# A change to a kernel

A Trainium2 kernel in raw Bass for eight cores. Each change is traced through the code before it is run; then its result is given, and at the end why.

## The inputs

From the reference program:

~~~python
kernel_name = 'mk_decoder_preln_d1_seqx_r4_e43b97'
~~~

The reference program's inputs, by name, type and shape, before any split over the cores:

~~~text
x: float32 [16, 112, 512]
ctx_2048: float32 [16, 375, 512]
mask_BxS2_ik0: int32 [16, 375]
L0_attn_Wq: float32 [512, 512]
L0_attn_Wk: float32 [512, 512]
L0_attn_Wv: float32 [512, 512]
L0_attn_Wo: float32 [512, 512]
L0_attn_Wdown: float32 [32, 32]
L0_attn_Wup: float32 [32, 32]
L0_xattn_Wq: float32 [512, 512]
L0_xattn_bq: float32 [512]
L0_xattn_Wk: float32 [512, 512]
L0_xattn_bk: float32 [512]
L0_xattn_Wv: float32 [512, 512]
L0_xattn_bv: float32 [512]
L0_xattn_Wo: float32 [512, 512]
L0_xattn_bo: float32 [512]
L0_xattn_ln_gamma: float32 [512]
L0_xattn_ln_beta: float32 [512]
L0_xattn_residual_scale: float32 []
L0_ffn_W1: float32 [2048, 512]
L0_ffn_W2: float32 [512, 2048]
L0_ffn_W3: float32 [2048, 512]
~~~

## The kernel

This version passes the check below. Parts that the changes do not touch are left out, as marked.

~~~python
import math
from contextlib import ExitStack
import concourse.bass as bass
from concourse import mybir
F32 = mybir.dt.float32
F32R = mybir.dt.float32r
I32 = mybir.dt.int32
ALU = mybir.AluOpType
ACT = mybir.ActivationFunctionType
AX_X = mybir.AxisListType.X
CORES = 8
B, T, D = 16, 112, 512
NB = B // CORES
S = 375
H, DH = 16, 32
F = 2048
P = 128
KC = D // P
HQ = P // DH
PT = NB * T
QT = HQ * T
KT = 3
KP = S // KT
SE = S + 1
EPS = 1e-5
SCALE = float(DH) ** -0.5
CLIP = 50.0
TOP, BOTTOM = math.exp(CLIP), math.exp(-CLIP)
HC = 256
CHUNKS = F // HC
FT = F // P
HSCALE = float(F) ** -0.5
W2T = 4
PIECES = FT // W2T
UNITS = NB * KC
TS = 4
HSLOTS = 6
GROUP = FT // 2
FFN_STEPS = [("rows", 0), ("rows", 1), ("turn", 0), ("rows", 2), ("turn", 1), ("had", 0), ("had", 1), ("rows", 3), ("turn", 2),
# ... lines 40 to 42 left out
HIDDEN_ORDER = [f for step, n in FFN_STEPS for f in ((2 * n, 2 * n + 1) if step == "turn" else (n,) if step == "up" else ())]
FFN_SPLITS = {("had", 1): "g0", ("had", 3): "g1", ("had", 7): "f6", ("had", 8): "f7", ("had", 12): "g2", ("had", 14): "g3"}
FFN_SPLITS_LO = {("had", 1): "g0", ("up", 8): "g1", ("up", 10): "f6", ("up", 11): "f7", ("up", 14): "g2", ("down", 0): "g3"}
FLY_AFTER = {("up", 9): (3, 4), ("up", 11): (7, 4), ("up", 12): (7, 8), ("up", 15): (11, 4)}
GROUP_AFTER = {("up", 13): 0}
CROSS_SPLITS = {0: ("f1", (0,)), 1: ("f1", (1,)), 2: ("f2", (0,)), 4: ("f2", (1,))}
SLOT = {"wk": 0, "wq": 1, "wv": 2, "ctx0": 0, "xk": 4, "ctx1": 1, "xv": 5, "wo": 3, "xq": 4, "xo": 0,
        "f0": 3, "f1": 1, "f2": 5, "f3": 4, "f4": 2, "f5": 0, "g0": 3, "g1": 1, "f6": 5, "f7": 4, "g2": 2, "g3": 0}
SPLITS = list(SLOT)
STAGED = [n for n in SPLITS if n not in ("wv", "ctx0")]
def on_pool(name, half):
    return name[0] in "fg" and half == 1
def hi_count(name, half):
    return 2 * SPLITS.index(name) + half + 1
def lo_count(name, half):
    done = [(n, h) for n in SPLITS for h in range(2) if on_pool(n, h) == on_pool(name, half)]
    return done.index((name, half)) + 1
def f32(ap):
    return ap.bitcast(F32)
def three_pass(pe, out, w, m, start, stop):
    pe.matmul(out, w[0], m[0], start=start, stop=False)
    pe.matmul(out, w[0], m[1], start=False, stop=False)
    return pe.matmul(out, w[1], m[0], start=False, stop=stop)
def both(pair, *index):
    return [part[index] for part in pair]
SEMS = ("zeroed kbd_zeroed consts_done w2_step rows_ready rsilu_done rhf_done turned ident_in diag_in had_in small_in wide_in bo_in "
        "stats_done aggr_done veps_done rstd_done xn_done xt_ready xt_hi_done xt_lo_done "
        "folds_ready folds_done had_done split_hi split_lo pool_lo "
        "k_ready kbd_hi_done kbd_lo_done q_ready qraw_done qf_ready q_hi_done q_lo_done v_ready v_done "
        "ck_ready ck_done cv_ready cv_done "
        "sc_ready mx_done bias_done exp_done rtotal_done norm_done pt_ready pt_done av_ready oraw_done "
        "of_ready ot_hi_done ot_lo_done y1_ready x1_done "
# ... lines 75 to 78 left out
def build(nc, dram):
    with ExitStack() as scope:
        home = {}
        cursor = [nc.sbuf_base]
        def sb(name, shape, dt=F32):
            home[name] = -(-cursor[0] // 32) * 32
            cursor[0] = home[name] + 4 * math.prod(shape[1:])
            return nc.alloc_sbuf_tensor_at(name, shape, dt, offset=home[name])
        def over(name, first, shape, dt=F32):
            return nc.alloc_sbuf_tensor_at(name, shape, dt, offset=home[first])
        def sem(name):
            return scope.enter_context(nc.semaphore(name))
        s = {n: sem(n) for n in SEMS}
        x_in = [sem(f"x_in_{j}") for j in range(NB)]
        arrived = {(n, h): sem(f"in_{n}_{h}") for n in SPLITS for h in range(2)}
        slots = [[sb(f"slot{n}_{part}", [P, KC * D], F32R) for part in ("hi", "lo")] for n in range(6)]
        raw = [sb(f"raw{n}", [P, KC * D]) for n in range(2)]
        x = sb("x", [T, NB, D])
        xn_rows = sb("xn", [P, NB * D])
        xn = xn_rows[0:T, :].rearrange("t (j d) -> t j d", j=NB)
        xt = [sb(f"xt_{part}", [P, KC, PT], F32R) for part in ("hi", "lo")]
        bd = [sb(f"bd_{part}", [P, KC, NB, HQ, T], F32R) for part in ("hi", "lo")]
        hs = [sb(f"hs_{part}", [P, KC * SE], F32R) for part in ("hi", "lo")]
        keys = over("keys", "hs_hi", [P, NB * KC * SE])
        cross = over("cross", "bd_hi", [P, KC * PT + 2 * NB * QT])
        k2 = keys[:].rearrange("p (j c s) -> p j c s", j=NB, c=KC)
        q2 = cross[:, 0:KC * PT].rearrange("p (c n) -> p c n", c=KC)
        work = sb("work", [P, 7680])
        ident = sb("ident", [P, P])
        had = sb("had", [P, P], F32R)
# ... lines 109 to 121 left out
        mx, bias = sb("mx", [T, KC, HQ]), sb("bias", [T, KC, HQ])
        total, rtotal = sb("total", [T, 2, HQ]), sb("rtotal", [T, 2, HQ])
        fence = sb("fence", [1, 1])
        bank = [scope.enter_context(nc.psum_tensor(f"bank{n}", [P, 512], F32)) for n in range(8)]
        down_bd, up_bd, had_raw = work[:, 0:P], work[:, P:2 * P], work[:, 2 * P:3 * P]
# ... lines 127 to 130 left out
        pt = work[0:T, 1920:1920 + 2 * QT].rearrange("t (b n) -> t b n", b=2)
# ... lines 132 to 139 left out
        at = FT * PT - NB * TS * HC
        rows_h = work[0:T, at:at + NB * TS * HC].rearrange("t (i n) -> t i n", n=HC)
        hsplit = [part[:, 0:HSLOTS * PT].rearrange("p (b t) -> p b t", b=HSLOTS) for part in hs]
        hid = [part[:].rearrange("p c j h t -> p (c j h t)").rearrange("p (f t) -> p f t", f=FT) for part in bd]
        def weight(name):
            return [part[:].rearrange("p (c d) -> p c d", c=KC) for part in slots[SLOT[name]]]
        def context(n):
            return [part[:, 0:KC * SE].rearrange("p (c s) -> p c s", c=KC) for part in slots[SLOT[f"ctx{n}"]]]
        QUERY_BANK = (4, 5, 6, 7)
        def out_bank(j, pair):
            return bank[4 + 2 * j + pair]
        GATE_BANK, UP_BANK = (2, 3), (0, 1)
# ... lines 152 to 154 left out
        def source(name):
            return {"wv": wv_raw, "ctx0": ctx0_raw}.get(name) if name in ("wv", "ctx0") else raw[STAGED.index(name) % 2][:]
# ... lines 157 to 163 left out
            return [src] + [part[:, r] for part in slots[SLOT[name]]]
        def slot_free(eng, name):
            for sem_name, value in {
                    "ctx0": (("k_ready", 2),), "ctx1": (("q_ready", 2),), "xq": (("ck_ready", 8),), "xo": (("cv_ready", 3),),
                    "f0": (("y1_ready", 2),), "f1": (("cv_ready", 6),), "f2": (("cv_ready", 6),), "f3": (("cq_ready", KC),),
                    "f4": (("x1_done", 1),), "f5": (("y2_ready", 2),), "g0": (("rows_ready", TS + 1),), "g1": (("rows_ready", TS + 2),),
                    "f6": (("rows_ready", TS + 3),), "f7": (("rows_ready", TS + 4),), "g2": (("up_ready", 2),), "g3": (("up_ready", 4),),
            }.get(name, ()):
                eng.wait_ge(s[sem_name], value)
        GROUP_STEPS = 2 * (2 * 2 + 1)
# ... lines 174 to 177 left out
        def _(sp):
            def load(name):
                before = STAGED[STAGED.index(name) - 2] if name in STAGED[2:] else None
                for half in range(2):
                    if before and before[0] == "g" and half == 1:
                        sp.wait_ge(s["w2_step"], 2 * int(before[1]) + 2)
                    elif before:
                        for h in range(2) if before[:3] == "ctx" or name[:3] == "ctx" else (half,):
                            sp.wait_ge(s["pool_lo" if on_pool(before, h) else "split_lo"], lo_count(before, h))
                    if name[:3] == "ctx":
                        n = KC * S // 2
                        dst = source(name)[:, half * n:(half + 1) * n]
                    elif name == "xo":
                        src = dram[name].rearrange("(h r) (m n) -> r h m n", h=HQ, m=KC)
                        dst = source(name).rearrange("p (h n) -> p h n", h=HQ)
                        hs_ = slice(2 * half, 2 * half + 2)
                        for mt in range(KC):
                            sp.dma_start(dst[DH * mt:DH * (mt + 1), hs_], src[:, hs_, mt]).then_inc(arrived[name, half], 16)
                        continue
                    else:
                        n = KC * D // 2
                        dst = source(name)[:, half * n:(half + 1) * n]
                    sp.dma_start(dst, dram[name][:, half * n:(half + 1) * n]).then_inc(arrived[name, half], 16)
            for j in range(NB):
                sp.dma_start(x[:, j], dram["x"][:, j]).then_inc(x_in[j], 16)
            sp.dma_start(ident[:], dram["ident"]).then_inc(s["ident_in"], 16)
            load("wk")
            load("wq")
            sp.wait_ge(s["zeroed"], 2)
            for g in range(HQ):
                r = slice(DH * g, DH * g + DH)
                sp.dma_start(down_bd[r, r], dram["wdown_t"]).then_inc(s["diag_in"], 16)
                sp.dma_start(up_bd[r, r], dram["wup"]).then_inc(s["diag_in"], 16)
            load("wv")
            load("ctx0")
            for dst, name in ((bq[:], "bq"), (bk[:], "bk"), (mask[:], "mask")):
                sp.dma_start(dst, dram[name]).then_inc(s["small_in"], 16)
            sp.dma_start(rs[:], dram["rs"].to_broadcast([P, 1])).then_inc(s["small_in"], 16)
            load("xk")
            sp.dma_start(had_raw, dram["had"]).then_inc(s["had_in"], 16)
            sp.dma_start(gamma, dram["gamma"].to_broadcast([T, D])).then_inc(s["wide_in"], 16)
            sp.dma_start(beta, dram["beta"].to_broadcast([T, D])).then_inc(s["wide_in"], 16)
            sp.dma_start(bv[:], dram["bv"].to_broadcast([KP, D])).then_inc(s["wide_in"], 16)
            for name in STAGED[3:]:
                load(name)
                if name == "xo":
                    sp.wait_ge(s["split_lo"], lo_count("ctx0", 1))
                    sp.dma_start(bo_row, dram["bo"]).then_inc(s["bo_in"], 16)
            for j in range(NB):
                sp.wait_ge(s["out_ready"], j + 1)
                sp.dma_start(dram["out"][j], x[:, j]).then_inc(s["out_done"], 16)
            sp.wait_ge(s["out_done"], 16 * NB)
        @block.gpsimd
        def _(pool):
            inverted = [0]
            def inverse_deviation(r, rows_):
                c = slice(rows_[0], rows_[-1] + 1)
                inverted[0] += 1
                pool.wait_ge(s["aggr_done"], NB * r + rows_[-1] + 1)
                pool.tensor_tensor(veps[:, c], mv[:, c, 1], eps[0:T, c], ALU.add).then_inc(s["veps_done"], 1)
                pool.wait_ge(s["veps_done"], inverted[0])
                pool.tensor_tensor(rstd[:, c], veps[:, c], minus_half[0:T, c], ALU.pow).then_inc(s["rstd_done"], 1)
            def normalise(u):
                pool.wait_ge(s["rtotal_done"], u + 1)
                pool.tensor_tensor(e[:, u % 2], e[:, u % 2], rtotal[:, u % 2].unsqueeze(2).to_broadcast([T, HQ, T]),
                                   ALU.mult).then_inc(s["norm_done"], 1)
# ... lines 244 to 252 left out
            def split_lo(name, parts=(0, 1)):
                pool.wait_ge(s["split_hi"], hi_count(name, 1))
                n = KC * D // 4
                r = slice(parts[0] * n, (parts[-1] + 1) * n)
                src, hi, lo = (a[:, r] for a in halves(name, 1))
                last = pool.tensor_tensor(lo, src, f32(hi), ALU.subtract)
                if parts[-1]:
                    last.then_inc(s["pool_lo"], 1)
# ... lines 261 to 269 left out
                pool.tensor_tensor(w2_diff[p % 2], a, b, ALU.subtract).then_inc(s["w2_step"], 1)
                pool.wait_ge(s["w2_step"], 2 * p + 1)
                pool.tensor_tensor(a, a, b, ALU.add).then_inc(s["w2_step"], 1)
            pool.memset(down_bd, 0.0).then_inc(s["zeroed"], 1)
            pool.memset(up_bd, 0.0).then_inc(s["zeroed"], 1)
            pool.memset(eps[:], EPS).then_inc(s["consts_done"], 1)
            pool.memset(minus_half[:], -0.5).then_inc(s["consts_done"], 1)
            pool.memset(ones[:], 1.0).then_inc(s["consts_done"], 1)
            pool.wait_ge(s["consts_done"], 3)
            for j in range(NB):
                inverse_deviation(0, (j,))
            for part in bd:
                pool.memset(f32(part[:]), 0.0).then_inc(s["kbd_zeroed"], 1)
            for u in range(UNITS):
                normalise(u)
            inverse_deviation(1, range(NB))
            pool.wait_ge(s["wide_in"], 48)
            pool.wait_ge(s["xn_done"], 4)
            for j in range(NB):
# ... lines 289 to 311 left out
        def _(pe):
            def split_ready(name, half=None):
                for h in range(2) if half is None else (half,):
                    pe.wait_ge(s["pool_lo" if on_pool(name, h) else "split_lo"], lo_count(name, h))
            def transpose_x(r, j, out):
                pe.wait_ge(s["xn_done"], NB * r + j + 1)
                for c in range(KC):
                    last = pe.transpose(out[:, c * T:(c + 1) * T], xn[:, j, c * P:(c + 1) * P], ident[0:T, 0:T])
                last.then_inc(s["xt_ready"], 1)
            def project(name, mts, out, ready, staged=False):
                w = weight(name)
                for o, mt in enumerate(mts):
                    for c in range(KC):
                        if staged and o == 0 and c % 2 == 0:
                            split_ready(name, c // 2)
                        last = three_pass(pe, out[:, o * PT:(o + 1) * PT], both(w, slice(None), c, slice(mt * P, (mt + 1) * P)),
                                          both(xt, slice(None), c), c == 0, c == KC - 1)
                last.then_inc(s[ready], 1)
            def rows(name, j, tokens, out, first=True):
                w = weight(name)
                for c in range(KC):
                    last = three_pass(pe, out, both(tokens, slice(None), c, slice(j * T, (j + 1) * T)), both(w, slice(None), c),
                                      first and c == 0, c == KC - 1)
                return last
            def context_keys(n, mt):
                w, ctx, out = weight("xk"), context(n), bank[4 + mt % 2]
                for c in range(KC):
                    last = three_pass(pe, out[:, 0:SE], both(w, slice(None), c, slice(mt * P, (mt + 1) * P)),
                                      both(ctx, slice(None), c), c == 0, c == KC - 1)
                last.then_inc(s["ck_ready"], 1)
            def context_values(n, kt, out, parts=range(KC)):
                w, ctx = weight("xv"), context(n)
                for c in parts:
                    last = three_pass(pe, out[0:KP, :], both(ctx, slice(None), c, slice(kt * KP, (kt + 1) * KP)),
                                      both(w, slice(None), c), c == 0, c == KC - 1)
                if KC - 1 in parts:
                    last.then_inc(s["cv_ready"], 1)
            def scores(u):
                j, mt = u // KC, u % KC
                if u >= 4:
                    pe.wait_ge(s["pt_done"], u - 3)
                three_pass(pe, bank[u % 4][0:T, 0:QT], both(xt, slice(None), mt, slice(j * T, (j + 1) * T)),
                           [part[:, mt, j].rearrange("p h t -> p (h t)") for part in bd], True, True).then_inc(s["sc_ready"], 1)
            def transpose_p(u):
                pe.wait_ge(s["norm_done"], u + 1)
                for h in range(HQ):
                    last = pe.transpose(bank[u % 4][0:T, h * T:(h + 1) * T], e[:, u % 2, h], ident[0:T, 0:T])
                last.then_inc(s["pt_ready"], 1)
            def attend(u):
                j, mt = u // KC, u % KC
                pe.wait_ge(s["pt_done"], u + 1)
                for h in range(HQ):
                    head = mt * HQ + h
                    last = pe.matmul(bank[6 + j][DH * h:DH * (h + 1), mt * T:(mt + 1) * T], v[:, j, head * DH:(head + 1) * DH],
                                     pt[:, u % 2, h * T:(h + 1) * T], start=True, stop=True)
                last.then_inc(s["av_ready"], 1)
            def fold_outputs(j):
                pe.wait_ge(s["oraw_done"], j + 1)
                pe.matmul(bank[6 + j][:, 0:QT], fold_v[:], oraw[:, j], start=True, stop=True).then_inc(s["of_ready"], 1)
            def self_output(j, out):
                pe.wait_ge(s["ot_lo_done"], j + 1)
                rows("wo", j, xt, out[0:T, :]).then_inc(s["y1_ready"], 1)
# ... lines 374 to 450 left out
            def down(f):
# ... lines 452 to 456 left out
                for j in range(NB):
                    last = three_pass(pe, bank[6 + j][0:T, :], both(hid, slice(None), f, slice(j * T, (j + 1) * T)),
                                      [part[:, at:at + D] for part in slots[SLOT[name]]], f == 0, f == FT - 1)
                    if f == FT - 1:
                        last.then_inc(s["y3_ready"], 1)
            pe.wait_ge(s["ident_in"], 16)
            for j in range(NB):
                transpose_x(0, j, bank[6 + j])
            pe.wait_ge(s["xt_lo_done"], 2)
            project("wk", (0, 1), bank[0], "k_ready", staged=True)
            project("wk", (2, 3), bank[1], "k_ready")
            pe.wait_ge(s["diag_in"], 16 * 2 * HQ)
            pe.matmul(bank[5][:, 0:P], down_bd, down_bd, start=True, stop=True)
            pe.matmul(bank[5][:, P:2 * P], down_bd, up_bd, start=True, stop=True).then_inc(s["folds_ready"], 1)
            project("wq", (0, 1), bank[2], "q_ready", staged=True)
            project("wq", (2, 3), bank[3], "q_ready")
            split_ready("wv")
            pe.wait_ge(s["folds_done"], 2)
            for j in range(NB):
                rows("wv", j, xt, bank[4 + j][0:T, :]).then_inc(s["v_ready"], 1)
            for half in range(2):
                pe.wait_ge(s["qraw_done"], half + 1)
                pe.matmul(bank[6 + half][:, 0:2 * PT], fold_q[:], qraw[:, 2 * half:2 * half + 2].rearrange("p c n -> p (c n)"),
                          start=True, stop=True).then_inc(s["qf_ready"], 1)
            split_ready("ctx0")
            split_ready("xk")
            pe.wait_ge(s["v_done"], 1)
            context_keys(0, 0)
            pe.wait_ge(s["kbd_lo_done"], KC)
            pe.wait_ge(s["qraw_done"], 2)
            for u in range(4):
                if u % 2 == 0:
                    pe.wait_ge(s["q_lo_done"], u // 2 + 1)
                scores(u)
            pe.wait_ge(s["v_done"], 2)
            context_keys(0, 1)
            pe.wait_ge(s["ck_done"], 1)
            context_keys(0, 2)
            for u in range(UNITS):
# ... lines 496 to 511 left out
                    pe.wait_ge(s["cv_done"], 1)
                    self_output(0, bank[4])
                attend(u)
                if u + 4 < UNITS:
                    scores(u + 4)
            pe.wait_ge(s["cv_done"], 2)
            context_values(0, 2, bank[5], (0,))
            fold_outputs(1)
# ... lines 520 to 570 left out
        def _(act):
            def split_hi(name, which=(0, 1)):
                for half in which:
                    if half == 0:
                        slot_free(act, name)
                    src, hi, _ = halves(name, half)
                    if name[0] == "g":
                        act.wait_ge(s["w2_step"], 2 * int(name[1]) + 2)
                    else:
                        act.wait_ge(arrived[name, half], 16 * KC if name == "xo" else 16)
                    act.activation(hi, src, ACT.Copy).then_inc(s["split_hi"], 1)
            def x_hi(r, j, src):
                act.wait_ge(s["xt_ready"], NB * r + j + 1)
                act.activation(xt[0][:, :, j * T:(j + 1) * T], src[:, 0:QT].rearrange("p (c t) -> p c t", c=KC),
                               ACT.Copy).then_inc(s["xt_hi_done"], 1)
            def diagonal_hi(mts, src, done):
                for o, mt in enumerate(mts):
                    for g in range(HQ):
                        r = slice(DH * g, DH * (g + 1))
                        dst, part = bd[0][r, mt, :, g], src[r, o * PT:(o + 1) * PT].rearrange("p (j t) -> p j t", j=NB)
                        last = act.activation(dst, part, ACT.Copy)
                    last.then_inc(s[done], 1)
            def context_keys(i):
                n, mt = i // KC, i % KC
                act.wait_ge(s["ck_ready"], i + 1)
                act.activation(k2[:, n, mt], bank[4 + mt % 2][:, 0:SE], ACT.Identity, bias=bk[:, mt:mt + 1]).then_inc(s["ck_done"], 1)
            def cross_query(mt):
                act.wait_ge(s["cq_ready"], mt + 1)
                act.activation(q2[:, mt], bank[QUERY_BANK[mt]][:, 0:PT], ACT.Identity, bias=bq[:, mt:mt + 1]).then_inc(s["q2_done"], 1)
            def exp(u):
                mt = u % KC
                act.wait_ge(s["bias_done"], u + 1)
                if u >= 2:
                    act.wait_ge(s["pt_ready"], u - 1)
                    act.wait_ge(s["rtotal_done"], u - 1)
                for h in range(HQ):
                    last = act.activation(e[:, u % 2, h], bank[u % 4][0:T, h * T:(h + 1) * T], ACT.Exp, bias=bias[:, mt, h:h + 1],
                                          scale=SCALE, accum_out=total[:, u % 2, h:h + 1])
                last.then_inc(s["exp_done"], 1)
            def pt_copy(u):
                act.wait_ge(s["pt_ready"], u + 1)
                if u >= 2:
                    act.wait_ge(s["av_ready"], u - 1)
                act.activation(pt[:, u % 2], bank[u % 4][0:T, 0:QT], ACT.Copy).then_inc(s["pt_done"], 1)
# ... lines 615 to 649 left out
            def hidden_hi(group):
                act.wait_ge(s["fly_step"], GROUP_STEPS * (group + 1))
                for f in range(group * GROUP, (group + 1) * GROUP, 2):
                    act.activation(hid[0][:, f:f + 2], fly[1][:, f:f + 2], ACT.Copy).then_inc(s["hid_hi_done"], 1)
            split_hi("wk", (0,))
            for j in range(NB):
                x_hi(0, j, bank[6 + j])
            split_hi("wk", (1,))
            split_hi("wq")
            split_hi("wv")
            act.wait_ge(s["kbd_zeroed"], 2)
            for half in range(2):
                act.wait_ge(s["k_ready"], half + 1)
                diagonal_hi((2 * half, 2 * half + 1), bank[half], "kbd_hi_done")
            for half in range(2):
                act.wait_ge(s["q_ready"], half + 1)
                act.activation(qraw[:, 2 * half:2 * half + 2].rearrange("p c n -> p (c n)"), bank[2 + half][:, 0:2 * PT],
                               ACT.Copy).then_inc(s["qraw_done"], 1)
            split_hi("ctx0")
            split_hi("xk")
            act.wait_ge(s["folds_done"], 2)
            act.wait_ge(s["had_done"], 1)
            for j in range(NB):
                act.wait_ge(s["v_ready"], j + 1)
                act.activation(v[:, j], bank[4 + j][0:T, :], ACT.Copy).then_inc(s["v_done"], 1)
            for half in range(2):
                act.wait_ge(s["qf_ready"], half + 1)
                act.activation(xt[0][:, 2 * half:2 * half + 2].rearrange("p c n -> p (c n)"), bank[6 + half][:, 0:2 * PT],
                               ACT.Copy).then_inc(s["q_hi_done"], 1)
            act.wait_ge(s["small_in"], 64)
            context_keys(0)
            exp(0)
# ... lines 682 to 740 left out
        def _(dve):
            def split_lo(name, which=(0, 1)):
                for half in which:
                    if not on_pool(name, half):
                        src, hi, lo = halves(name, half)
                        dve.wait_ge(s["split_hi"], hi_count(name, half))
                        dve.tensor_tensor(lo, src, f32(hi), ALU.subtract).then_inc(s["split_lo"], 1)
            def statistics(r, rows_):
                for j in rows_:
                    n = NB * r + j
                    dve.bn_stats(st[:, j], x[:, j]).then_inc(s["stats_done"], 1)
                dve.wait_ge(s["stats_done"], n + 1)
                dve.memset(fence[:], 0.0)
                for j in rows_:
                    dve.bn_aggr(mv[:, j], st[:, j]).then_inc(s["aggr_done"], 1)
            def apply(r, rows_, ready):
                dve.wait_ge(s["rstd_done"], ready)
                for j in rows_:
                    dve.tensor_scalar(xn[:, j], x[:, j], mv[:, j, 0:1], rstd[:, j:j + 1], ALU.subtract, ALU.mult).then_inc(s["xn_done"], 1)
            def x_lo(r, j, src):
                dve.wait_ge(s["xt_hi_done"], NB * r + j + 1)
                dve.tensor_tensor(xt[1][:, :, j * T:(j + 1) * T], src[:, 0:QT].rearrange("p (c t) -> p c t", c=KC),
                                  f32(xt[0][:, :, j * T:(j + 1) * T]), ALU.subtract).then_inc(s["xt_lo_done"], 1)
            def diagonal_lo(mts, src, hi_done, done):
                dve.wait_ge(s[hi_done], mts[-1] + 1)
                for o, mt in enumerate(mts):
                    for g in range(HQ):
                        r = slice(DH * g, DH * (g + 1))
                        hi, lo = bd[0][r, mt, :, g], bd[1][r, mt, :, g]
                        part = src[r, o * PT:(o + 1) * PT].rearrange("p (j t) -> p j t", j=NB)
                        last = dve.tensor_tensor(lo, part, f32(hi), ALU.subtract)
                    last.then_inc(s[done], 1)
            def context_values(i, src):
                dve.wait_ge(s["cv_ready"], i + 1)
                dve.tensor_tensor(v2[:, i // KT, i % KT], src[0:KP, :], bv[:], ALU.add).then_inc(s["cv_done"], 1)
            def maximum(u):
                mt = u % KC
                dve.wait_ge(s["sc_ready"], u + 1)
                if u >= 4:
                    dve.wait_ge(s["exp_done"], u - 3)
                dve.reduce_max(mx[:, mt], bank[u % 4][0:T, 0:QT].rearrange("t (h k) -> t h k", h=HQ), AX_X).then_inc(s["mx_done"], 1)
                dve.wait_ge(s["mx_done"], u + 1)
                dve.tensor_scalar(bias[:, mt], mx[:, mt], -SCALE, None, ALU.mult).then_inc(s["bias_done"], 1)
            def invert_total(u):
                dve.wait_ge(s["exp_done"], u + 1)
                if u >= 2:
                    dve.wait_ge(s["norm_done"], u - 1)
                dve.reciprocal(rtotal[:, u % 2], total[:, u % 2]).then_inc(s["rtotal_done"], 1)
# ... lines 789 to 833 left out
            def rows_hidden(i):
                dve.wait_ge(s["rsilu_done"], i + 1)
                dve.tensor_tensor(rows_h[:, i], gs[0:T, i % 2], bank[i % 4][0:T, HC:2 * HC], ALU.mult).then_inc(s["rhf_done"], 1)
# ... lines 837 to 867 left out
                statistics(0, (j,))
            for j in range(NB):
                apply(0, (j,), j + 1)
            split_lo("wk", (0,))
            for j in range(NB):
                x_lo(0, j, bank[6 + j])
            split_lo("wk", (1,))
            split_lo("wq")
            split_lo("wv")
            dve.wait_ge(s["folds_ready"], 1)
            dve.tensor_copy(fold_q[:], bank[5][:, 0:P]).then_inc(s["folds_done"], 1)
            dve.tensor_copy(fold_v[:], bank[5][:, P:2 * P]).then_inc(s["folds_done"], 1)
            for half in range(2):
                diagonal_lo((2 * half, 2 * half + 1), bank[half], "kbd_hi_done", "kbd_lo_done")
            split_lo("ctx0")
            split_lo("xk")
            dve.wait_ge(s["had_in"], 16)
            dve.tensor_copy(had[:], had_raw).then_inc(s["had_done"], 1)
            for half in range(2):
                dve.wait_ge(s["q_hi_done"], half + 1)
                dve.tensor_tensor(xt[1][:, 2 * half:2 * half + 2].rearrange("p c n -> p (c n)"), bank[6 + half][:, 0:2 * PT],
                                  f32(xt[0][:, 2 * half:2 * half + 2].rearrange("p c n -> p (c n)")), ALU.subtract).then_inc(s["q_lo_done"], 1)
            dve.wait_ge(s["small_in"], 64)
            maximum(0)
            maximum(1)
            split_lo("ctx1", (0,))
            invert_total(0)
            maximum(2)
            maximum(3)
# ... lines 897 to 991 left out
    def stationary(w):
        return w.T.reshape(KC, P, D).transpose(1, 0, 2).reshape(P, KC * D)
    def column(v):
        return v.reshape(KC, P).T
    def hidden(w):
        return w.T.reshape(KC, P, CHUNKS, HC).transpose(2, 1, 0, 3).reshape(CHUNKS, P, KC * HC)
# ... lines 998 to 1018 left out
        own = {"x": i["x"][r].transpose(1, 0, 2), "mask": i["mask_BxS2_ik0"][r].reshape(NB, KT, KP).transpose(2, 0, 1).reshape(KP, NB * KT)}
# ... lines 1020 to 1023 left out
def kernel(**inputs):
# ... lines 1025 to 1029 left out
    dram = {n[3:]: nc.dram_tensor(n, a.shape, mybir.dt.from_np(a.dtype), kind="ExternalInput").ap() for n, a in cores[0].items()}
    dram["out"] = nc.dram_tensor("out", (NB, T, D), F32, kind="ExternalOutput").ap()
# ... lines 1032 to 1035 left out
~~~

## The check

Each version is built for the chip and then run in the instruction-level simulator with its race detector on. The run must end, and the outputs must be finite and agree with the reference within bounds. A version can fail by a data race, a semaphore race, a deadlock, NaN or inf, wrong values, a read of memory that it has not written, or a refusal by the build. The simulator fills memory that was never written with NaN and refuses most reads of bytes that still belong to an earlier tile.

## Change 1, to the kernel above

~~~diff
--- before.py
+++ after.py
@@ -46,10 +46,11 @@
 FLY_AFTER = {("up", 9): (3, 4), ("up", 11): (7, 4), ("up", 12): (7, 8), ("up", 15): (11, 4)}
 GROUP_AFTER = {("up", 13): 0}
 CROSS_SPLITS = {0: ("f1", (0,)), 1: ("f1", (1,)), 2: ("f2", (0,)), 4: ("f2", (1,))}
-SLOT = {"wk": 0, "wq": 1, "wv": 2, "ctx0": 0, "xk": 4, "ctx1": 1, "xv": 5, "wo": 3, "xq": 4, "xo": 0,
+SLOT = {"wv": 2, "ctx0": 0, "xk": 4, "ctx1": 1, "xv": 5, "wo": 3, "xq": 4, "xo": 0,
         "f0": 3, "f1": 1, "f2": 5, "f3": 4, "f4": 2, "f5": 0, "g0": 3, "g1": 1, "f6": 5, "f7": 4, "g2": 2, "g3": 0}
+PLAIN = ["wq", "wk"]
 SPLITS = list(SLOT)
-STAGED = [n for n in SPLITS if n not in ("wv", "ctx0")]
+STAGED = PLAIN + [n for n in SPLITS if n not in ("wv", "ctx0")]
 def on_pool(name, half):
     return name[0] in "fg" and half == 1
 def hi_count(name, half):
@@ -65,10 +66,10 @@
     return pe.matmul(out, w[1], m[0], start=False, stop=stop)
 def both(pair, *index):
     return [part[index] for part in pair]
-SEMS = ("zeroed kbd_zeroed consts_done w2_step rows_ready rsilu_done rhf_done turned ident_in diag_in had_in small_in wide_in bo_in "
-        "stats_done aggr_done veps_done rstd_done xn_done xt_ready xt_hi_done xt_lo_done "
+SEMS = ("zeroed padded consts_done w2_step rows_ready rsilu_done rhf_done turned ident_in diag_in had_in small_in wide_in bo_in "
+        "stats_done aggr_done veps_done rstd_done xn_done xt_ready x32_done xt_hi_done xt_lo_done "
         "folds_ready folds_done had_done split_hi split_lo pool_lo "
-        "k_ready kbd_hi_done kbd_lo_done q_ready qraw_done qf_ready q_hi_done q_lo_done v_ready v_done "
+        "k_ready ks_done q_ready qraw_done qf_ready qs_done v_ready v_done "
         "ck_ready ck_done cv_ready cv_done "
         "sc_ready mx_done bias_done exp_done rtotal_done norm_done pt_ready pt_done av_ready oraw_done "
         "of_ready ot_hi_done ot_lo_done y1_ready x1_done "
@@ -90,18 +91,20 @@
             return scope.enter_context(nc.semaphore(name))
         s = {n: sem(n) for n in SEMS}
         x_in = [sem(f"x_in_{j}") for j in range(NB)]
-        arrived = {(n, h): sem(f"in_{n}_{h}") for n in SPLITS for h in range(2)}
+        arrived = {(n, h): sem(f"in_{n}_{h}") for n in PLAIN + SPLITS for h in range(2)}
         slots = [[sb(f"slot{n}_{part}", [P, KC * D], F32R) for part in ("hi", "lo")] for n in range(6)]
         raw = [sb(f"raw{n}", [P, KC * D]) for n in range(2)]
         x = sb("x", [T, NB, D])
         xn_rows = sb("xn", [P, NB * D])
         xn = xn_rows[0:T, :].rearrange("t (j d) -> t j d", j=NB)
         xt = [sb(f"xt_{part}", [P, KC, PT], F32R) for part in ("hi", "lo")]
-        bd = [sb(f"bd_{part}", [P, KC, NB, HQ, T], F32R) for part in ("hi", "lo")]
+        hid_rows = [sb(f"hid_{part}", [P, FT * PT], F32R) for part in ("hi", "lo")]
         hs = [sb(f"hs_{part}", [P, KC * SE], F32R) for part in ("hi", "lo")]
         keys = over("keys", "hs_hi", [P, NB * KC * SE])
-        cross = over("cross", "bd_hi", [P, KC * PT + 2 * NB * QT])
+        cross = over("cross", "hid_hi", [P, KC * PT + 2 * NB * QT])
         k2 = keys[:].rearrange("p (j c s) -> p j c s", j=NB, c=KC)
+        own = over("own", "hid_lo", [P, 3 * KC * PT])
+        x32, ks, qs = (own[:, n * KC * PT:(n + 1) * KC * PT].rearrange("p (c n) -> p c n", c=KC) for n in range(3))
         q2 = cross[:, 0:KC * PT].rearrange("p (c n) -> p c n", c=KC)
         work = sb("work", [P, 7680])
         ident = sb("ident", [P, P])
@@ -140,7 +143,7 @@
         at = FT * PT - NB * TS * HC
         rows_h = work[0:T, at:at + NB * TS * HC].rearrange("t (i n) -> t i n", n=HC)
         hsplit = [part[:, 0:HSLOTS * PT].rearrange("p (b t) -> p b t", b=HSLOTS) for part in hs]
-        hid = [part[:].rearrange("p c j h t -> p (c j h t)").rearrange("p (f t) -> p f t", f=FT) for part in bd]
+        hid = [part[:].rearrange("p (f t) -> p f t", f=FT) for part in hid_rows]
         def weight(name):
             return [part[:].rearrange("p (c d) -> p c d", c=KC) for part in slots[SLOT[name]]]
         def context(n):
@@ -164,7 +167,7 @@
             return [src] + [part[:, r] for part in slots[SLOT[name]]]
         def slot_free(eng, name):
             for sem_name, value in {
-                    "ctx0": (("k_ready", 2),), "ctx1": (("q_ready", 2),), "xq": (("ck_ready", 8),), "xo": (("cv_ready", 3),),
+                    "xq": (("ck_ready", 8),), "xo": (("cv_ready", 3),),
                     "f0": (("y1_ready", 2),), "f1": (("cv_ready", 6),), "f2": (("cv_ready", 6),), "f3": (("cq_ready", KC),),
                     "f4": (("x1_done", 1),), "f5": (("y2_ready", 2),), "g0": (("rows_ready", TS + 1),), "g1": (("rows_ready", TS + 2),),
                     "f6": (("rows_ready", TS + 3),), "f7": (("rows_ready", TS + 4),), "g2": (("up_ready", 2),), "g3": (("up_ready", 4),),
@@ -178,6 +181,9 @@
         def _(sp):
             def load(name):
                 before = STAGED[STAGED.index(name) - 2] if name in STAGED[2:] else None
+                if before in PLAIN:
+                    sp.wait_ge(s["q_ready" if before == "wq" else "k_ready"], 2)
+                    before = None
                 for half in range(2):
                     if before and before[0] == "g" and half == 1:
                         sp.wait_ge(s["w2_step"], 2 * int(before[1]) + 2)
@@ -187,7 +193,7 @@
                     if name[:3] == "ctx":
                         n = KC * S // 2
                         dst = source(name)[:, half * n:(half + 1) * n]
-                    elif name == "xo":
+                    elif name in ("wo", "xo"):
                         src = dram[name].rearrange("(h r) (m n) -> r h m n", h=HQ, m=KC)
                         dst = source(name).rearrange("p (h n) -> p h n", h=HQ)
                         hs_ = slice(2 * half, 2 * half + 2)
@@ -201,13 +207,8 @@
             for j in range(NB):
                 sp.dma_start(x[:, j], dram["x"][:, j]).then_inc(x_in[j], 16)
             sp.dma_start(ident[:], dram["ident"]).then_inc(s["ident_in"], 16)
+            load("wq")
             load("wk")
-            load("wq")
-            sp.wait_ge(s["zeroed"], 2)
-            for g in range(HQ):
-                r = slice(DH * g, DH * g + DH)
-                sp.dma_start(down_bd[r, r], dram["wdown_t"]).then_inc(s["diag_in"], 16)
-                sp.dma_start(up_bd[r, r], dram["wup"]).then_inc(s["diag_in"], 16)
             load("wv")
             load("ctx0")
             for dst, name in ((bq[:], "bq"), (bk[:], "bk"), (mask[:], "mask")):
@@ -218,7 +219,7 @@
             sp.dma_start(gamma, dram["gamma"].to_broadcast([T, D])).then_inc(s["wide_in"], 16)
             sp.dma_start(beta, dram["beta"].to_broadcast([T, D])).then_inc(s["wide_in"], 16)
             sp.dma_start(bv[:], dram["bv"].to_broadcast([KP, D])).then_inc(s["wide_in"], 16)
-            for name in STAGED[3:]:
+            for name in STAGED[STAGED.index("xk") + 1:]:
                 load(name)
                 if name == "xo":
                     sp.wait_ge(s["split_lo"], lo_count("ctx0", 1))
@@ -275,11 +276,12 @@
             pool.memset(eps[:], EPS).then_inc(s["consts_done"], 1)
             pool.memset(minus_half[:], -0.5).then_inc(s["consts_done"], 1)
             pool.memset(ones[:], 1.0).then_inc(s["consts_done"], 1)
+            for n in range(NB):
+                for part in context(n):
+                    pool.memset(f32(part[:, :, S:SE]), 0.0).then_inc(s["padded"], 1)
             pool.wait_ge(s["consts_done"], 3)
             for j in range(NB):
                 inverse_deviation(0, (j,))
-            for part in bd:
-                pool.memset(f32(part[:]), 0.0).then_inc(s["kbd_zeroed"], 1)
             for u in range(UNITS):
                 normalise(u)
             inverse_deviation(1, range(NB))
@@ -327,6 +329,14 @@
                         last = three_pass(pe, out[:, o * PT:(o + 1) * PT], both(w, slice(None), c, slice(mt * P, (mt + 1) * P)),
                                           both(xt, slice(None), c), c == 0, c == KC - 1)
                 last.then_inc(s[ready], 1)
+            def project_plain(name, mts, out, ready):
+                w = source(name).rearrange("p (c d) -> p c d", c=KC)
+                for o, mt in enumerate(mts):
+                    for c in range(KC):
+                        if mts[0] == 0 and o == 0 and c % 2 == 0:
+                            pe.wait_ge(arrived[name, c // 2], 16)
+                        last = pe.matmul(out[:, o * PT:(o + 1) * PT], w[:, c, mt * P:(mt + 1) * P], x32[:, c], start=c == 0, stop=c == KC - 1)
+                last.then_inc(s[ready], 1)
             def rows(name, j, tokens, out, first=True):
                 w = weight(name)
                 for c in range(KC):
@@ -346,24 +356,29 @@
                                       both(w, slice(None), c), c == 0, c == KC - 1)
                 if KC - 1 in parts:
                     last.then_inc(s["cv_ready"], 1)
-            def scores(u):
-                j, mt = u // KC, u % KC
-                if u >= 4:
-                    pe.wait_ge(s["pt_done"], u - 3)
-                three_pass(pe, bank[u % 4][0:T, 0:QT], both(xt, slice(None), mt, slice(j * T, (j + 1) * T)),
-                           [part[:, mt, j].rearrange("p h t -> p (h t)") for part in bd], True, True).then_inc(s["sc_ready"], 1)
+            def scores(us):
+                for u in us:
+                    if u >= 4:
+                        pe.wait_ge(s["pt_done"], u - 3)
+                for mt in range(KC):
+                    for u in us:
+                        j, h = u // HQ, u % HQ
+                        r, tokens = slice(DH * h, DH * (h + 1)), slice(j * T, (j + 1) * T)
+                        last = pe.matmul(bank[h][0:T, mt * T:(mt + 1) * T], qs[r, mt, tokens], ks[r, mt, tokens], start=True, stop=True)
+                        if mt == KC - 1:
+                            last.then_inc(s["sc_ready"], 1)
             def transpose_p(u):
                 pe.wait_ge(s["norm_done"], u + 1)
                 for h in range(HQ):
                     last = pe.transpose(bank[u % 4][0:T, h * T:(h + 1) * T], e[:, u % 2, h], ident[0:T, 0:T])
                 last.then_inc(s["pt_ready"], 1)
             def attend(u):
-                j, mt = u // KC, u % KC
+                j, h = u // HQ, u % HQ
                 pe.wait_ge(s["pt_done"], u + 1)
-                for h in range(HQ):
+                for mt in range(KC):
                     head = mt * HQ + h
-                    last = pe.matmul(bank[6 + j][DH * h:DH * (h + 1), mt * T:(mt + 1) * T], v[:, j, head * DH:(head + 1) * DH],
-                                     pt[:, u % 2, h * T:(h + 1) * T], start=True, stop=True)
+                    last = pe.matmul(bank[6 + j][DH * mt:DH * (mt + 1), h * T:(h + 1) * T], v[:, j, head * DH:(head + 1) * DH],
+                                     pt[:, u % 2, mt * T:(mt + 1) * T], start=True, stop=True)
                 last.then_inc(s["av_ready"], 1)
             def fold_outputs(j):
                 pe.wait_ge(s["oraw_done"], j + 1)
@@ -462,32 +477,30 @@
             pe.wait_ge(s["ident_in"], 16)
             for j in range(NB):
                 transpose_x(0, j, bank[6 + j])
-            pe.wait_ge(s["xt_lo_done"], 2)
-            project("wk", (0, 1), bank[0], "k_ready", staged=True)
-            project("wk", (2, 3), bank[1], "k_ready")
+            pe.wait_ge(s["x32_done"], 2)
+            project_plain("wq", (0, 1), bank[2], "q_ready")
+            project_plain("wq", (2, 3), bank[3], "q_ready")
             pe.wait_ge(s["diag_in"], 16 * 2 * HQ)
             pe.matmul(bank[5][:, 0:P], down_bd, down_bd, start=True, stop=True)
             pe.matmul(bank[5][:, P:2 * P], down_bd, up_bd, start=True, stop=True).then_inc(s["folds_ready"], 1)
-            project("wq", (0, 1), bank[2], "q_ready", staged=True)
-            project("wq", (2, 3), bank[3], "q_ready")
-            split_ready("wv")
+            project_plain("wk", (0, 1), bank[0], "k_ready")
+            project_plain("wk", (2, 3), bank[1], "k_ready")
             pe.wait_ge(s["folds_done"], 2)
-            for j in range(NB):
-                rows("wv", j, xt, bank[4 + j][0:T, :]).then_inc(s["v_ready"], 1)
             for half in range(2):
                 pe.wait_ge(s["qraw_done"], half + 1)
                 pe.matmul(bank[6 + half][:, 0:2 * PT], fold_q[:], qraw[:, 2 * half:2 * half + 2].rearrange("p c n -> p (c n)"),
                           start=True, stop=True).then_inc(s["qf_ready"], 1)
+            split_ready("wv")
+            pe.wait_ge(s["xt_lo_done"], 2)
+            rows("wv", 0, xt, bank[4][0:T, :]).then_inc(s["v_ready"], 1)
+            pe.wait_ge(s["ks_done"], 2)
+            pe.wait_ge(s["qs_done"], 2)
+            scores(range(HQ))
+            rows("wv", 1, xt, bank[5][0:T, :]).then_inc(s["v_ready"], 1)
             split_ready("ctx0")
             split_ready("xk")
             pe.wait_ge(s["v_done"], 1)
             context_keys(0, 0)
-            pe.wait_ge(s["kbd_lo_done"], KC)
-            pe.wait_ge(s["qraw_done"], 2)
-            for u in range(4):
-                if u % 2 == 0:
-                    pe.wait_ge(s["q_lo_done"], u // 2 + 1)
-                scores(u)
             pe.wait_ge(s["v_done"], 2)
             context_keys(0, 1)
             pe.wait_ge(s["ck_done"], 1)
@@ -512,8 +525,8 @@
                     pe.wait_ge(s["cv_done"], 1)
                     self_output(0, bank[4])
                 attend(u)
-                if u + 4 < UNITS:
-                    scores(u + 4)
+                if u in (1, 3):
+                    scores((u + 3, u + 4))
             pe.wait_ge(s["cv_done"], 2)
             context_values(0, 2, bank[5], (0,))
             fold_outputs(1)
@@ -577,19 +590,12 @@
                     if name[0] == "g":
                         act.wait_ge(s["w2_step"], 2 * int(name[1]) + 2)
                     else:
-                        act.wait_ge(arrived[name, half], 16 * KC if name == "xo" else 16)
+                        act.wait_ge(arrived[name, half], 16 * KC if name in ("wo", "xo") else 16)
                     act.activation(hi, src, ACT.Copy).then_inc(s["split_hi"], 1)
             def x_hi(r, j, src):
                 act.wait_ge(s["xt_ready"], NB * r + j + 1)
                 act.activation(xt[0][:, :, j * T:(j + 1) * T], src[:, 0:QT].rearrange("p (c t) -> p c t", c=KC),
                                ACT.Copy).then_inc(s["xt_hi_done"], 1)
-            def diagonal_hi(mts, src, done):
-                for o, mt in enumerate(mts):
-                    for g in range(HQ):
-                        r = slice(DH * g, DH * (g + 1))
-                        dst, part = bd[0][r, mt, :, g], src[r, o * PT:(o + 1) * PT].rearrange("p (j t) -> p j t", j=NB)
-                        last = act.activation(dst, part, ACT.Copy)
-                    last.then_inc(s[done], 1)
             def context_keys(i):
                 n, mt = i // KC, i % KC
                 act.wait_ge(s["ck_ready"], i + 1)
@@ -598,14 +604,14 @@
                 act.wait_ge(s["cq_ready"], mt + 1)
                 act.activation(q2[:, mt], bank[QUERY_BANK[mt]][:, 0:PT], ACT.Identity, bias=bq[:, mt:mt + 1]).then_inc(s["q2_done"], 1)
             def exp(u):
-                mt = u % KC
+                h = u % HQ
                 act.wait_ge(s["bias_done"], u + 1)
                 if u >= 2:
                     act.wait_ge(s["pt_ready"], u - 1)
                     act.wait_ge(s["rtotal_done"], u - 1)
-                for h in range(HQ):
-                    last = act.activation(e[:, u % 2, h], bank[u % 4][0:T, h * T:(h + 1) * T], ACT.Exp, bias=bias[:, mt, h:h + 1],
-                                          scale=SCALE, accum_out=total[:, u % 2, h:h + 1])
+                for mt in range(KC):
+                    last = act.activation(e[:, u % 2, mt], bank[h][0:T, mt * T:(mt + 1) * T], ACT.Exp, bias=bias[:, h, mt:mt + 1],
+                                          scale=SCALE, accum_out=total[:, u % 2, mt:mt + 1])
                 last.then_inc(s["exp_done"], 1)
             def pt_copy(u):
                 act.wait_ge(s["pt_ready"], u + 1)
@@ -651,31 +657,35 @@
                 act.wait_ge(s["fly_step"], GROUP_STEPS * (group + 1))
                 for f in range(group * GROUP, (group + 1) * GROUP, 2):
                     act.activation(hid[0][:, f:f + 2], fly[1][:, f:f + 2], ACT.Copy).then_inc(s["hid_hi_done"], 1)
-            split_hi("wk", (0,))
-            for j in range(NB):
-                x_hi(0, j, bank[6 + j])
-            split_hi("wk", (1,))
-            split_hi("wq")
-            split_hi("wv")
-            act.wait_ge(s["kbd_zeroed"], 2)
-            for half in range(2):
-                act.wait_ge(s["k_ready"], half + 1)
-                diagonal_hi((2 * half, 2 * half + 1), bank[half], "kbd_hi_done")
-            for half in range(2):
+            act.wait_ge(s["zeroed"], 2)
+            for g in range(HQ):
+                r = slice(DH * g, DH * g + DH)
+                act.dma_start(down_bd[r, r], dram["wdown_t"]).then_inc(s["diag_in"], 16)
+                act.dma_start(up_bd[r, r], dram["wup"]).then_inc(s["diag_in"], 16)
+            for j in range(NB):
+                act.wait_ge(s["x32_done"], j + 1)
+                act.activation(xt[0][:, :, j * T:(j + 1) * T], x32[:, :, j * T:(j + 1) * T], ACT.Copy).then_inc(s["xt_hi_done"], 1)
+            def raw_queries(half):
                 act.wait_ge(s["q_ready"], half + 1)
                 act.activation(qraw[:, 2 * half:2 * half + 2].rearrange("p c n -> p (c n)"), bank[2 + half][:, 0:2 * PT],
                                ACT.Copy).then_inc(s["qraw_done"], 1)
+            def own_keys(half):
+                act.wait_ge(s["k_ready"], half + 1)
+                act.activation(ks[:, 2 * half:2 * half + 2].rearrange("p c n -> p (c n)"), bank[half][:, 0:2 * PT],
+                               ACT.Copy).then_inc(s["ks_done"], 1)
+            raw_queries(0)
+            raw_queries(1)
+            split_hi("wv", (0,))
+            own_keys(0)
+            split_hi("wv", (1,))
+            own_keys(1)
             split_hi("ctx0")
-            split_hi("xk")
             act.wait_ge(s["folds_done"], 2)
             act.wait_ge(s["had_done"], 1)
             for j in range(NB):
                 act.wait_ge(s["v_ready"], j + 1)
                 act.activation(v[:, j], bank[4 + j][0:T, :], ACT.Copy).then_inc(s["v_done"], 1)
-            for half in range(2):
-                act.wait_ge(s["qf_ready"], half + 1)
-                act.activation(xt[0][:, 2 * half:2 * half + 2].rearrange("p c n -> p (c n)"), bank[6 + half][:, 0:2 * PT],
-                               ACT.Copy).then_inc(s["q_hi_done"], 1)
+            split_hi("xk")
             act.wait_ge(s["small_in"], 64)
             context_keys(0)
             exp(0)
@@ -761,26 +771,24 @@
                 dve.wait_ge(s["xt_hi_done"], NB * r + j + 1)
                 dve.tensor_tensor(xt[1][:, :, j * T:(j + 1) * T], src[:, 0:QT].rearrange("p (c t) -> p c t", c=KC),
                                   f32(xt[0][:, :, j * T:(j + 1) * T]), ALU.subtract).then_inc(s["xt_lo_done"], 1)
-            def diagonal_lo(mts, src, hi_done, done):
-                dve.wait_ge(s[hi_done], mts[-1] + 1)
-                for o, mt in enumerate(mts):
-                    for g in range(HQ):
-                        r = slice(DH * g, DH * (g + 1))
-                        hi, lo = bd[0][r, mt, :, g], bd[1][r, mt, :, g]
-                        part = src[r, o * PT:(o + 1) * PT].rearrange("p (j t) -> p j t", j=NB)
-                        last = dve.tensor_tensor(lo, part, f32(hi), ALU.subtract)
-                    last.then_inc(s[done], 1)
+            def own_x(j):
+                dve.wait_ge(s["xt_ready"], j + 1)
+                dve.tensor_copy(x32[:, :, j * T:(j + 1) * T], bank[6 + j][:, 0:QT].rearrange("p (c t) -> p c t", c=KC)).then_inc(s["x32_done"], 1)
+            def own_x_lo(j):
+                dve.wait_ge(s["xt_hi_done"], j + 1)
+                dve.tensor_tensor(xt[1][:, :, j * T:(j + 1) * T], x32[:, :, j * T:(j + 1) * T], f32(xt[0][:, :, j * T:(j + 1) * T]),
+                                  ALU.subtract).then_inc(s["xt_lo_done"], 1)
             def context_values(i, src):
                 dve.wait_ge(s["cv_ready"], i + 1)
                 dve.tensor_tensor(v2[:, i // KT, i % KT], src[0:KP, :], bv[:], ALU.add).then_inc(s["cv_done"], 1)
             def maximum(u):
-                mt = u % KC
+                h = u % HQ
                 dve.wait_ge(s["sc_ready"], u + 1)
                 if u >= 4:
                     dve.wait_ge(s["exp_done"], u - 3)
-                dve.reduce_max(mx[:, mt], bank[u % 4][0:T, 0:QT].rearrange("t (h k) -> t h k", h=HQ), AX_X).then_inc(s["mx_done"], 1)
+                dve.reduce_max(mx[:, h], bank[h][0:T, 0:QT].rearrange("t (c k) -> t c k", c=KC), AX_X).then_inc(s["mx_done"], 1)
                 dve.wait_ge(s["mx_done"], u + 1)
-                dve.tensor_scalar(bias[:, mt], mx[:, mt], -SCALE, None, ALU.mult).then_inc(s["bias_done"], 1)
+                dve.tensor_scalar(bias[:, h], mx[:, h], -SCALE, None, ALU.mult).then_inc(s["bias_done"], 1)
             def invert_total(u):
                 dve.wait_ge(s["exp_done"], u + 1)
                 if u >= 2:
@@ -868,28 +876,24 @@
                 statistics(0, (j,))
             for j in range(NB):
                 apply(0, (j,), j + 1)
-            split_lo("wk", (0,))
-            for j in range(NB):
-                x_lo(0, j, bank[6 + j])
-            split_lo("wk", (1,))
-            split_lo("wq")
-            split_lo("wv")
+            for j in range(NB):
+                own_x(j)
+            for j in range(NB):
+                own_x_lo(j)
             dve.wait_ge(s["folds_ready"], 1)
             dve.tensor_copy(fold_q[:], bank[5][:, 0:P]).then_inc(s["folds_done"], 1)
             dve.tensor_copy(fold_v[:], bank[5][:, P:2 * P]).then_inc(s["folds_done"], 1)
+            split_lo("wv")
             for half in range(2):
-                diagonal_lo((2 * half, 2 * half + 1), bank[half], "kbd_hi_done", "kbd_lo_done")
+                dve.wait_ge(s["qf_ready"], half + 1)
+                dve.tensor_copy(qs[:, 2 * half:2 * half + 2].rearrange("p c n -> p (c n)"), bank[6 + half][:, 0:2 * PT]).then_inc(s["qs_done"], 1)
             split_lo("ctx0")
-            split_lo("xk")
             dve.wait_ge(s["had_in"], 16)
             dve.tensor_copy(had[:], had_raw).then_inc(s["had_done"], 1)
-            for half in range(2):
-                dve.wait_ge(s["q_hi_done"], half + 1)
-                dve.tensor_tensor(xt[1][:, 2 * half:2 * half + 2].rearrange("p c n -> p (c n)"), bank[6 + half][:, 0:2 * PT],
-                                  f32(xt[0][:, 2 * half:2 * half + 2].rearrange("p c n -> p (c n)")), ALU.subtract).then_inc(s["q_lo_done"], 1)
             dve.wait_ge(s["small_in"], 64)
             maximum(0)
             maximum(1)
+            split_lo("xk")
             split_lo("ctx1", (0,))
             invert_total(0)
             maximum(2)
~~~

### Trace

1. Hunks in order.
 - `SLOT`, `PLAIN`, `STAGED`: wq and wk lose their hi/lo slots and keep only staging buffers.
 - `SEMS`: kbd_*, q_hi_done and q_lo_done go; padded, x32_done, ks_done and qs_done come.
 - `hid_rows` replaces `bd`; `own` (x32, ks, qs) lies over hid_lo.
 - `slot_free` drops ctx0 and ctx1.
 - SP: new wait for a PLAIN predecessor, wo loaded like xo, wq first, diagonal DMAs removed.
 - Pool: pad memsets added, bd memsets removed.
 - PE: `project_plain`, `scores(us)`, `attend`, a new prologue, scores in pairs.
 - ACT: diagonal DMAs, wo count, `exp`, prologue.
 - DVE: `own_x`, `own_x_lo`, `maximum`, prologue.

2. Space. Old bd part: 4·2·4·112 = 3584 words. New hid part: 16·224 = 3584. `own` takes 3·4·224 = 2688, inside it; `cross` takes 896 + 1792 = 2688, inside hid_hi. No growth. x32, ks and qs are disjoint thirds of hid_lo, and `cross` is in the other part. The FFN's late writes of hid_lo follow the scores as they followed the reads of bd_lo.

3. Staging. STAGED is wq, wk, xk, ctx1, ..., so wq uses raw0, wk raw1, xk raw0, ctx1 raw1. Is raw0 overwritten while PE reads wq? `load("xk")` has before = wq and waits q_ready 2, set by the last matmul of the second wq projection; matmuls complete in program order. ctx1 waits k_ready 2. `before = None` then skips the split waits, which would have no entry for PLAIN names. The remaining loop starts at index 3, ctx1. Closed.

4. Counts. SPLITS is now wv, ctx0, xk, ctx1. ACT issues wv(0), wv(1), ctx0, xk: hi counts 1 to 6 match. DVE issues wv, ctx0, xk, ctx1(0): lo counts 1 to 7 match.

5. Context padding. `context_keys` reads SE = 376 columns, while the source has 375 per chunk. Slots 0 and 1 no longer hold weights, so who writes column 375? Pool does: `pool.memset(f32(part[:, :, S:SE]), 0.0)`, both parts of both contexts. No printed line waits on `padded`. Is the PE read ordered? Pool runs the memsets before `inverse_deviation`, whose pow increments rstd_done. DVE `apply` waits rstd_done, then xn_done goes to PE's transposes, well before `context_keys(0, 0)`. The Trainium skill's GPSIMD page has each Q7 core finish its share of one instruction before starting the next, and an instruction complete only when all eight cores signal, idle ones included. So completion of the pow covers the memsets, core 7 too. Its warning concerns a following Pool instruction reading another core's partitions, which is not this case. Closed through rstd_done.

6. Diagonal DMAs on ACT. `act.wait_ge(s["zeroed"], 2)` precedes eight DMAs; PE waits 16·2·4 = 128. SP's zeroed wait went with its DMAs. Closed.

7. x path. PE transposes into banks 6 and 7; DVE copies them to x32 after xt_ready; ACT makes xt[0] after x32_done; DVE makes xt[1] after xt_hi_done. PE waits x32_done 2 before projecting and xt_lo_done 2 before `rows("wv", 0)`. Both counters reach 2, so the NB·r offsets of the second norm hold. `project_plain` pairs F32 raw with F32 x32 and waits `arrived[name, c // 2]` at c = 0 and 2.

8. Banks. wq writes 2, 3; folds 5; wk 0, 1; the query fold 6, 7, after x32_done, so `own_x` has finished reading. Scores write 0 to 3 after ks_done 2 (banks 0, 1 read) and after qraw_done 2 (banks 2, 3 read). `rows("wv", 1)` writes bank 5 after folds_done 2. `context_keys` takes bank 4 after v_done 1 and bank 5 after v_done 2. `attend` writes 6 and 7 after qs_done 2. No collision.

9. Could `qraw` overlap wv_raw or ctx0_raw, now that it is written earlier? Those addresses are left out. The earlier version wrote qraw with no wait on DVE's wv lo split or on the ctx0 load, so an overlap would already have raced there. The v copies still follow the ctx0 split through had_done. Closed.

10. Scores. Operands are 32 partitions starting at 32h, output `bank[h][0:T, mt*T:...]`. The PSUM page forbids different row tiles in one bank at once; here row tile h writes only bank h. First trip: mt = 0, u = 0..3 go to banks 0..3. Last: mt = 3, each u increments sc_ready in u order. Every matmul has start=True; clearing the bank's bits leaves data alone and nothing accumulates. Output is query rows by key columns, as before.

11. Softmax indices. Unit u has h = u % 4 and blocks mt. `maximum`, `bias[:, h, mt]`, `e[:, u % 2, mt]`, `total[:, u % 2, mt]` and `attend`'s `pt[:, u % 2, mt*T...]` agree; head = mt·4 + h matches k rows 32h of chunk mt. Outputs land at partitions 32·mt, columns h·T: mt and h have swapped places. The fold is the same block on each diagonal, so it is indifferent. wo must permute alike: the load puts src[r, h, mt] at partitions 32·mt, chunk h. It does, with four DMAs per half and a wait of 64. Correct.

12. Late scores. After attend(1) come units 4 and 5, after attend(3) 6 and 7. sc_ready 5 now follows attend(1), not attend(0). Does this close a cycle? `maximum(4)` holds DVE until attend(1), which needs pt_done 2, hence exp(1), invert_total(1), normalise(1) and transpose_p(1). DVE's printed order is invert_total(0), maximum(2), maximum(3); invert_total(1) must precede maximum(4), and PE must not require transpose_p(2) before attend(1) if invert_total(2) follows maximum(4). Those loop lines are left out, so this stays a residual doubt. On the printed lines, scores(4)'s own wait pt_done 1 and scores(5)'s pt_done 2 are met by attend(1)'s wait of 2.

13. Prologue order. ACT: raw_queries, wv(0), own_keys(0), wv(1), own_keys(1), ctx0, v copies, xk. The v copies need v_ready 2, which follows scores, needing ks_done 2 (already issued) and qs_done 2. DVE reaches qs after split_lo wv, fed by ACT before any v wait. ACT's had_done needs DVE's ctx0 split, fed by ACT's ctx0, and had_in, which SP issues after a wait on q_ready only. DVE's xk split follows maximum(0) and maximum(1), which need sc_ready 2, issued before PE waits for xk. No cycle.

14. No fault follows from the printed lines. The riskiest new access is PE's read of the padded column with no wait on `padded`, closed by the rstd_done to xn_done chain. The delayed units 4 and 6 leave some risk of a deadlock. The forecast is a pass.

Verdict before the run: it passes the check (chance of passing: 77 in 100).

### Result

The version passed the check. It also gave the right result on a Trainium2 chip.

## Why change 1 passed

A near version read memory that it had not written, or went out of bounds:

~~~text
RuntimeError: Attempt to read data for sbuf tensor slot0_hi_49 (id: 6) accessed memory that's partially uninitialized
~~~

From that version to this one:

~~~diff
--- before.py
+++ after.py
@@ -67,5 +67,5 @@
 def both(pair, *index):
     return [part[index] for part in pair]
-SEMS = ("zeroed consts_done w2_step rows_ready rsilu_done rhf_done turned ident_in diag_in had_in small_in wide_in bo_in "
+SEMS = ("zeroed padded consts_done w2_step rows_ready rsilu_done rhf_done turned ident_in diag_in had_in small_in wide_in bo_in "
         "stats_done aggr_done veps_done rstd_done xn_done xt_ready x32_done xt_hi_done xt_lo_done "
         "folds_ready folds_done had_done split_hi split_lo pool_lo "
@@ -277,4 +277,7 @@
             pool.memset(minus_half[:], -0.5).then_inc(s["consts_done"], 1)
             pool.memset(ones[:], 1.0).then_inc(s["consts_done"], 1)
+            for n in range(NB):
+                for part in context(n):
+                    pool.memset(f32(part[:, :, S:SE]), 0.0).then_inc(s["padded"], 1)
             pool.wait_ge(s["consts_done"], 3)
             for j in range(NB):
~~~

`context_keys` passes `both(ctx, slice(None), c)` to PE, and `context(n)` views each slot part as KC rows of SE = 376 columns. The source holds S = 375 columns per chunk, so column 375 is padding, at elements 375, 751, 1127 and 1503. In the kernel before the change, wk filled slot 0 and wq slot 1, all 2048 elements of each part, before ctx0 and ctx1 took those slots, so old finite weights lay in the padding. The change takes wq and wk out of `SLOT`, and nothing else fills those elements before `context_keys` reads them.

`pool.memset(f32(part[:, :, S:SE]), 0.0)` now does, over two contexts and two parts. Without it the near version stopped with "slot0_hi_49 ... partially uninitialized": slot 0 hi is ctx0's part, and the reader is likely `context_keys(0, 0)`, which the message does not name.

Nothing waits on `padded`: the near version lacks that name, and no wait is among the lines that differ. Order comes from the code: the memsets precede `inverse_deviation`, its pow increments `rstd_done`, DVE's `apply` waits for it and increments `xn_done`, and PE waits for that in `transpose_x`. The Trainium skill's GPSIMD page has an instruction complete only when all eight cores are done, idle ones answering too, so the pow on 112 partitions also covers the core that has none.

The trace in hindsight. Step 2 has a slip: x32, ks and qs are thirds of `own`, 896 words each, not of hid_lo, which has 3584. Step 5 decided it: it found that column 375 lost its writer, named the memsets, and closed the order through `rstd_done` and `xn_done`; the near version's message, which names slot 0's hi part but no reader, fits that read. Recounts hold: 2688 of 3584 words, hi counts 1 to 6, lo counts 1 to 7, `diag_in` 128, a wo wait of 64. Step 12 left a doubt about a cycle around scores 4 to 7 because the loop lines are left out; the run ended, so there is none. Step 2 on the late hid_lo writes and step 9 on the `qraw` addresses also rested on left-out lines; the pass with the race detector on settles both for the simulator, and the right result on the chip agrees.

To carry over. When a change takes a tenant out of a shared slot, list the elements that a later tenant reads but does not write itself, find their new writer, and follow the semaphore chain from that writer to the first read.
